# A change to a kernel

A Trainium2 kernel in raw Bass. Each change is traced through the code before it is run; then its result is given, and at the end why.

## The inputs

From the reference program:

~~~python
kernel_name = 'mk_macaron_d1_jaxref_r8_edc369'
_drawn_inputs = setup_inputs
def setup_inputs(seed: int=0):
    np.random.seed(seed)
    _w = jnp.asarray
    def _L0_attn_setup():
        import jax, jax.numpy as jnp
        import numpy as np
        D_MODEL = 128
        NUM_HEADS = 16
        B, S = (1, 512)
        key = jax.random.key(seed)
        kx, kq, kk, kv, ko = jax.random.split(key, 5)
        std = (1.0 / D_MODEL) ** 0.5
        def trunc(k):
            return std * jax.random.truncated_normal(k, -3.0, 3.0, (D_MODEL, D_MODEL), dtype=jnp.float32)
        return {'x': jax.random.normal(kx, (B, S, D_MODEL), dtype=jnp.float32), 'W_Q': trunc(kq), 'W_K': trunc(kk), 'W_V': trunc(kv), 'W_O': trunc(ko)}
    _L0_attn_in = _L0_attn_setup()
    def _L0_ffn_setup():
        import jax, jax.numpy as jnp
        import numpy as np
        NUM_EXPERTS = 8
        TOP_K = 2
        def _swiglu(x, w1, w2, w3):
            return jax.nn.silu(x @ w1) * (x @ w3) @ w2
        key = jax.random.key(seed)
        ks = jax.random.split(key, 9)
        B, S, D, H, E = (1, 128, 128, 128, NUM_EXPERTS)
        std = 0.02
        return {'x': jax.random.normal(ks[0], (B, S, D), jnp.float32), 'router_w': jax.random.normal(ks[1], (D, E), jnp.float32) * std, 'expert_bias': jnp.zeros((E,), jnp.float32), 'w1': jax.random.normal(ks[2], (E, D, H), jnp.float32) * std, 'w2': jax.random.normal(ks[3], (E, H, D), jnp.float32) * std, 'w3': jax.random.normal(ks[4], (E, D, H), jnp.float32) * std, 'sw1': jax.random.normal(ks[5], (D, H), jnp.float32) * std, 'sw2': jax.random.normal(ks[6], (H, D), jnp.float32) * std, 'sw3': jax.random.normal(ks[7], (D, H), jnp.float32) * std}
    _L0_ffn_in = _L0_ffn_setup()
    _d = {'L0_attn_x': _L0_attn_in['x'], 'L0_attn_W_Q': _L0_attn_in['W_Q'], 'L0_attn_W_K': _L0_attn_in['W_K'], 'L0_attn_W_V': _L0_attn_in['W_V'], 'L0_attn_W_O': _L0_attn_in['W_O'], 'L0_ffn_router_w': _L0_ffn_in['router_w'], 'L0_ffn_expert_bias': _L0_ffn_in['expert_bias'], 'L0_ffn_w1': _L0_ffn_in['w1'], 'L0_ffn_w2': _L0_ffn_in['w2'], 'L0_ffn_w3': _L0_ffn_in['w3'], 'L0_ffn_sw1': _L0_ffn_in['sw1'], 'L0_ffn_sw2': _L0_ffn_in['sw2'], 'L0_ffn_sw3': _L0_ffn_in['sw3']}
    _x0 = _d['L0_attn_x']
    _d['L0_attn_x'] = jax.random.normal(jax.random.fold_in(jax.random.key(seed), 1), (32, 256, 128), dtype=_x0.dtype)
    del _x0
    return _d
def setup_inputs(seed=0):
    import zlib
    import numpy as np
    out = dict(_drawn_inputs(seed))
    spreads = {'L0_ffn_expert_bias': (0.0, 0.8)}
    factors = {'L0_ffn_router_w': 8.0,
     'L0_ffn_w1': 8.0,
     'L0_ffn_w2': 8.0,
     'L0_ffn_w3': 8.0,
     'L0_ffn_sw1': 8.0,
     'L0_ffn_sw2': 8.0,
     'L0_ffn_sw3': 8.0}
    for name, (base, spread) in spreads.items():
        noise = np.random.default_rng([zlib.crc32(name.encode()), seed]).standard_normal(out[name].shape)
        drawn = base * np.exp(spread * noise) if base else spread * noise
        out[name] = jnp.asarray(drawn.astype(out[name].dtype))
    for name, factor in factors.items():
        out[name] = (out[name] * factor).astype(out[name].dtype)
    return out
~~~

## The kernel

This version passes the check below. Parts that the changes do not touch are left out, as marked.

~~~python
from contextlib import ExitStack
import concourse.bass as bass
from concourse import mybir
ALU = mybir.AluOpType
ACT = mybir.ActivationFunctionType
AX = mybir.AxisListType
F32 = mybir.dt.float32
F16 = mybir.dt.float16
BF16 = mybir.dt.bfloat16
P = 128
SEQ = 256
TILES = 4
CHUNK = TILES * P
CHUNKS = 32 * SEQ // CHUNK
# ... lines 15 to 23 left out
SCALE = float(HEAD) ** -0.5
UNITS = 4
FAR = 1e30
GATE_PLACES = (0, 0, 0, 0, 0, 1, 2, 2, 2, 4, 6, 8, 10, 12, 14, 16, 18, 20, 21)
GATE_STEPS = GATE_PLACES[-1]
DMA = 16
def run_pairs(eng, chunk):
    chunk(0, 0)
    chunk(1, 1)
    with eng.Fori(1, CHUNKS // 2 - 1) as pair:
        chunk(pair * 2, 0)
        chunk(pair * 2 + 1, 1)
    chunk(CHUNKS - 2, 0)
    chunk(CHUNKS - 1, 1)
def is_first(c):
    return isinstance(c, int) and c == 0
def is_last(c):
    return isinstance(c, int) and c == CHUNKS - 1
def exists(c):
    return not isinstance(c, int) or 0 <= c < CHUNKS
def wait_count(eng, sem, value):
# ... lines 45 to 55 stand in the diff
        nc.vector.bn_aggr(buf["moments"][:, t, :], buf["stats"][:, t, :]).then_inc(step, 1)
def norm_root(pool, nc, c, buf, step, rooted):
    pool.wait_ge(step, (c + 1) * LN_STEPS)
# ... lines 59 to 68 stand in the diff
class WeightPreparation:
    def __init__(self, nc, ctx, consts, w, ffn, attn, bias, router):
        def sb(name, shape, dt):
            return ctx.enter_context(nc.sbuf_tensor(name, shape, dt))
        def sem(name):
            return ctx.enter_context(nc.semaphore(name))
        self.nc, self.consts, self.w = nc, consts, w
# ... lines 76 to 80 left out
        self.loaded = {n: sem(f"{n}_loaded") for n in WEIGHTS}
        self.hi_done = {n: sem(f"{n}_hi_done") for n in WEIGHTS}
        self.lo_done = {n: sem(f"{n}_lo_done") for n in WEIGHTS}
        self.bias_loaded, self.zeroed, self.ident_done = sem("bias_loaded"), sem("zeroed"), sem("ident_done")
        self.pool_tables, self.dve_tables, self.attn_turned = sem("pool_tables"), sem("dve_tables"), sem("attn_turned")
# ... lines 86 to 104 left out
    def pool_consts(self, pool):
        nc, consts = self.nc, self.consts
# ... lines 107 to 112 left out
        nc.gpsimd.memset(consts["eps"][:, :], LN_EPS).then_inc(self.pool_tables, 1)
        nc.gpsimd.memset(consts["power"][:, :], -0.5).then_inc(self.pool_tables, 1)
# ... lines 115 to 119 left out
        nc, consts = self.nc, self.consts
# ... lines 121 to 143 left out
            src = self.view(name)
        self.nc.scalar.activation(self.part(name, "hi"), src, ACT.Copy).then_inc(self.hi_done[name], 1)
    def low(self, eng, engine, name, bank=None):
        eng.wait_ge(self.hi_done[name], 1)
        src = bank[:, :].rearrange("p (i n) -> p i n", n=P) if name == "attn" else self.view(name)
        engine.tensor_tensor(self.part(name, "lo"), src, self.part(name, "hi"),
# ... lines 150 to 156 stand in the diff
        def bank(name):
            return ctx.enter_context(nc.psum_tensor(f"{name}_{phase}", [P, CHUNK], F32))
# ... lines 159 to 173 stand in the diff
        h_hi = [sb(f"h_hi{s}", [P, CHUNK], F16) for s in range(3)]
        h_lo = [sb(f"h_lo{s}", [P, CHUNK], F16) for s in range(3)]
        yt = sb("yt", [P, CHUNK], F32)
        gate_t = [sb(f"gate_t{s}", [2 * EXPERTS, CHUNK], F16) for s in range(2)]
        g = {n: sb(n, [P, TILES, EXPERTS], F32) for n in
             ("shifted", "expd", "score", "biased", "hit", "rank", "first", "rest", "second", "gate")}
        top = {n: sb(n, [P, TILES], F32) for n in ("peak", "total", "inverse", "best1", "who1", "best2", "who2")}
        gate_parts = sb("gate_parts", [P, TILES, 2 * EXPERTS], F16)
        a_bank = [bank(f"a{s}") for s in range(2)]
        b_bank = [bank(f"b{s}") for s in range(2)]
# ... lines 184 to 193 stand in the diff
            sem(n) for n in ("a_done", "b_done", "silu_done", "prod_done", "gate_b_done", "h_done"))
        hhi_done, hlo_done, w2_done, yt_done, y_tok_done, x_added, stored = (
            sem(n) for n in ("hhi_done", "hlo_done", "w2_done", "yt_done", "y_tok_done", "x_added", "stored"))
        block = ctx.enter_context(nc.Block())
        @block.sync
        def _(sp):
            if x_dram is not None:
                src = x_dram.rearrange("(c p) d -> p c d", p=P)
                for c in range(CHUNKS):
# ... lines 203 to 205 left out
                    sp.dma_start(x[:, c * TILES:(c + 1) * TILES, :],
                                 src[:, c * TILES:(c + 1) * TILES, :]).then_inc(x_loaded[c % 2], DMA)
            if out is not None:
                dst = out.rearrange("(c p) d -> p c d", p=P)
                with sp.Fori(0, CHUNKS) as c:
                    sp.wait_ge(x_added, c + 1)
                    sp.dma_start(dst[:, bass.ds(c * TILES, TILES), :],
                                 x[:, bass.ds(c * TILES, TILES), :]).then_inc(stored, DMA)
                sp.wait_ge(stored, CHUNKS * DMA)
# ... lines 215 to 229 stand in the diff
                def wide(v):
                    return v[:, :].unsqueeze(2).to_broadcast([P, TILES, EXPERTS])
                bias = consts["bias"][:, :].unsqueeze(1).to_broadcast([P, TILES, EXPERTS])
                order = consts["order"][:, :].unsqueeze(1).to_broadcast([P, TILES, EXPERTS])
                for step in range(first, last):
                    if step == 0:
                        dve.wait_ge(logits_done, c + 1)
                    elif step == 2:
                        dve.wait_ge(expd_done, c + 1)
                    else:
                        dve.wait_ge(gate_step, c * GATE_STEPS + step)
                    if step == 0:
                        done = nc.vector.tensor_reduce(top["peak"][:, :], logits, AX.X, ALU.max)
                    elif step == 1:
                        done = nc.vector.tensor_tensor(g["shifted"][:, :, :], logits, wide(top["peak"]), ALU.subtract)
                    elif step == 2:
                        done = nc.vector.tensor_reduce(top["total"][:, :], g["expd"][:, :, :], AX.X, ALU.add)
                    elif step == 3:
                        done = nc.vector.reciprocal(top["inverse"][:, :], top["total"][:, :])
                    elif step == 4:
                        done = nc.vector.tensor_tensor(g["score"][:, :, :], g["expd"][:, :, :], wide(top["inverse"]),
                                                       ALU.mult)
                    elif step == 5:
                        done = nc.vector.tensor_tensor(g["biased"][:, :, :], g["score"][:, :, :], bias, ALU.add)
                    elif step == 6:
                        done = nc.vector.tensor_reduce(top["best1"][:, :], g["biased"][:, :, :], AX.X, ALU.max)
                    elif step == 7:
                        done = nc.vector.tensor_tensor(g["hit"][:, :, :], g["biased"][:, :, :], wide(top["best1"]),
                                                       ALU.is_equal)
                    elif step == 8:
                        done = nc.vector.tensor_tensor(g["rank"][:, :, :], g["hit"][:, :, :], order, ALU.mult)
                    elif step == 9:
                        done = nc.vector.tensor_reduce(top["who1"][:, :], g["rank"][:, :, :], AX.X, ALU.max)
                    elif step == 10:
                        done = nc.vector.tensor_tensor(g["first"][:, :, :], g["rank"][:, :, :], wide(top["who1"]),
                                                       ALU.is_equal)
                    elif step == 11:
                        done = nc.vector.scalar_tensor_tensor(g["rest"][:, :, :], g["first"][:, :, :], -FAR,
                                                              g["biased"][:, :, :], ALU.mult, ALU.add)
                    elif step == 12:
                        done = nc.vector.tensor_reduce(top["best2"][:, :], g["rest"][:, :, :], AX.X, ALU.max)
                    elif step == 13:
                        done = nc.vector.tensor_tensor(g["hit"][:, :, :], g["rest"][:, :, :], wide(top["best2"]),
                                                       ALU.is_equal)
                    elif step == 14:
                        done = nc.vector.tensor_tensor(g["rank"][:, :, :], g["hit"][:, :, :], order, ALU.mult)
                    elif step == 15:
                        done = nc.vector.tensor_reduce(top["who2"][:, :], g["rank"][:, :, :], AX.X, ALU.max)
                    elif step == 16:
                        done = nc.vector.tensor_tensor(g["second"][:, :, :], g["rank"][:, :, :], wide(top["who2"]),
                                                       ALU.is_equal)
                    elif step == 17:
                        done = nc.vector.tensor_tensor(g["hit"][:, :, :], g["first"][:, :, :], g["second"][:, :, :],
                                                       ALU.add)
                    elif step == 18:
                        done = nc.vector.tensor_tensor(g["gate"][:, :, :], g["hit"][:, :, :], g["score"][:, :, :],
                                                       ALU.mult)
                    elif step == 19:
# ... lines 288 to 293 left out
            def beside(c, e, place):
                first, last = GATE_PLACES[2 * e + place], GATE_PLACES[2 * e + place + 1]
                if not is_last(c):
                    gates(c + 1, first, last)
# ... lines 298 to 311 left out
                dve.wait_ge(gate_b_done, gated + 1)
                nc.vector.tensor_tensor(h[e % 3][:, :], prod[:, :], gate_bank[:, :], ALU.mult).then_inc(h_done, 1)
            def residual(c):
                dve.wait_ge(y_tok_done, c + 1)
                nc.vector.tensor_tensor(x[:, bass.ds(c * TILES, TILES), :], x[:, bass.ds(c * TILES, TILES), :],
                                        t_bank[:, :].rearrange("p (t d) -> p t d", d=P), ALU.add).then_inc(x_added, 1)
# ... lines 318 to 346 stand in the diff
            run_pairs(dve, chunk)
            if prepare:
                select_heads(nc, consts, prepare.dve_tables)
            residual(CHUNKS - 1)
# ... lines 351 to 364 stand in the diff
                    pairs = ((xt_hi, w["router_hi"]), (xt_hi, w["router_lo"]), (xt_lo, w["router_hi"]))
                    for i, (xs, ws) in enumerate(pairs):
                        last = nc.tensor.matmul(logits[:, t, :], xs[slot][:, tile], ws[:, :],
                                                start=(i == 0), stop=(i == 2))
                last.then_inc(logits_done, 1)
            def turn_gates(c):
                pe.wait_ge(gate_step, (c + 1) * GATE_STEPS)
                for t in range(TILES):
                    last = nc.tensor.transpose(gate_tp[:, t * P:(t + 1) * P], gate_parts[:, t, :],
                                               consts["ident16"][:, :])
                last.then_inc(gate_tp_done, 1)
# ... lines 376 to 383 stand in the diff
                    wait_count(pe, free, n - 1)
                    pairs = ((w[name + "_hi"], xt_hi), (w[name + "_lo"], xt_hi), (w[name + "_hi"], xt_lo))
                    for i, (ws, xs) in enumerate(pairs):
                        last = nc.tensor.matmul(dst[k][:, :], ws[:, e, :], xs[slot][:, :], start=(i == 0), stop=(i == 2))
                    last.then_inc(done, 1)
# ... lines 389 to 394 left out
            def down(c, slot, e):
# ... lines 396 to 398 left out
                if prepare and is_first(c) and e == 0:
# ... lines 400 to 402 left out
                    wait_count(pe, yt_done, c)
                pairs = ((w["w2_hi"], h_hi), (w["w2_lo"], h_hi), (w["w2_hi"], h_lo))
                for i, (ws, hs) in enumerate(pairs):
                    last = nc.tensor.matmul(y_bank[:, :], ws[:, e, :], hs[k][:, :],
                                            start=(e == 0 and i == 0), stop=(e == STEPS - 1 and i == 2))
# ... lines 408 to 429 stand in the diff
                    if e == 4 and not is_first(c):
# ... lines 431 to 437 stand in the diff
            if prepare:
                prepare.turn_attn(pe, y_bank)
                prepare.wait_dve_tables(pe)
            run_pairs(pe, chunk)
            for e in range(STEPS - LAG, STEPS):
                down(CHUNKS - 1, 1, e)
            turn_y(CHUNKS - 1)
# ... lines 445 to 451 stand in the diff
                act.wait_ge(gate_step, c * GATE_STEPS + 2)
                nc.scalar.activation(g["expd"][:, :, :], g["shifted"][:, :, :], ACT.Exp).then_inc(expd_done, 1)
            def take_gates(c, slot):
                act.wait_ge(gate_tp_done, c + 1)
                wait_count(act, gate_b_done, (c - 1) * EXPERTS)
                nc.scalar.activation(gate_t[slot][:, :], gate_tp, ACT.Copy).then_inc(gate_t_done, 1)
# ... lines 458 to 471 left out
            def take_y(c):
                act.wait_ge(w2_done, (c + 1) * STEPS)
                wait_count(act, y_tok_done, c)
                nc.scalar.activation(yt[:, :], y_bank[:, :], ACT.Copy, scale=0.5).then_inc(yt_done, 1)
            def chunk(c, slot):
                for e in range(STEPS):
# ... lines 478 to 497 stand in the diff
            expd(0)
            if prepare:
                prepare.high(act, "attn", y_bank)
            run_pairs(act, chunk)
            split_h(CHUNKS - 1, 1, STEPS - 1)
            take_y(CHUNKS - 1)
        @block.gpsimd
        def _(pool):
            def low_part(c, e):
                n, k = c * STEPS + e, e % 3
                pool.wait_ge(hhi_done, n + 1)
                wait_count(pool, w2_done, n - 2)
                nc.gpsimd.tensor_tensor(h_lo[k][:, :], h[k][:, :], h_hi[k][:, :], ALU.subtract).then_inc(hlo_done, 1)
# ... lines 511 to 525 stand in the diff
    for name, places in (("sel_q_hi", (0, 1)), ("sel_q_lo", (2,)), ("sel_k_hi", (0, 2)), ("sel_k_lo", (1,))):
        table = consts[name][:, :, :].rearrange("p g (j r) -> p g j r", r=ROWS)
        for place in range(ROWS // HEAD):
            dst = table[:, :, :, place * HEAD:(place + 1) * HEAD]
            if place in places:
# ... lines 531 to 534 left out
                            ALU.add).then_inc(done, 1)
PLACES = (((), ("q",), ("k",)), (("o10",), ("o11",), ("Q00",)), (("K00",), ("Q01",), ("K01",)),
          (("m10", "m11"), ("y1",), ()),
          (("z1",), ("Q10",), ("K10",)), (("o00",), ("o01",), ("Q11",)), (("K11",), ("y0",), ("v",)),
          (("m00", "m01"), ("x",), ("z0",)))
# ... lines 540 to 547 stand in the diff
        n = sum(len(jobs_of(t)) for t in range(-2, turn)) + jobs_of(turn).index(name)
# ... lines 549 to 555 stand in the diff
        def bank(name):
            return ctx.enter_context(nc.psum_tensor(f"{name}_at", [P, CHUNK], F32))
# ... lines 558 to 571 stand in the diff
        v_ones = [sb(f"v_ones{s}", [P, TILES, HEADS, ROWS], F32) for s in range(2)]
        neg_max = [sb(f"neg_max{b}", [P, 2, GROUPS, UNITS, ROWS], F16) for b in range(2)]
        probs = [sb(f"probs{s}", [P, 3, CHUNK], F32) for s in range(2)]
        o_t = [sb(f"o_t{s}", [P, UNITS, SEQ], F32) for s in range(2)]
        inv = sb("inv", [P, 2, UNITS, GROUPS], F32)
        y = sb("y", [P, 2, P], F32)
        yt_hi, yt_lo = sb("yt_hi", [P, SEQ], F16), sb("yt_lo", [P, SEQ], F16)
        score_bank = [bank(f"score{s}") for s in range(2)]
        prob_bank = [bank(f"prob{i}") for i in range(3)]
        o_bank = bank("o")
# ... lines 582 to 588 stand in the diff
        st_done, exp_done, masked, pv_done, o_done = (
            sem(n) for n in ("st_done", "exp_done", "masked", "pv_done", "o_done"))
        block = ctx.enter_context(nc.Block())
        def take(eng, c, name):
            k, before = job_at(c, name)
            eng.wait_ge(job_written[k], before + 1)
            return job_bank[k], job_taken[k]
        def wait_taken(eng, c, name):
            k, before = job_at(c, name)
            eng.wait_ge(job_taken[k], before + 1)
        def unit_ahead(c, slot, b, j):
            at = b * UNITS + j + UNITS + 1
            later, at = divmod(at, 2 * UNITS)
            return (c + later, (slot + later) % 2, *divmod(at, UNITS)) if exists(c + later) else None
        def packed(pack, name):
            b, half = int(name[1]), int(name[2])
            return pack[:, 2 * half:2 * half + 2, b * SEQ:(b + 1) * SEQ]
        def unit_rows(j):
# ... lines 607 to 613 stand in the diff
            def begin(c, name):
                k, before = job_at(c, name)
                wait_count(pe, job_taken[k], before)
                return job_bank[k], job_written[k]
            def product(dst, pairs):
                for n, (stationary, moving) in enumerate(pairs):
                    last = nc.tensor.matmul(dst, stationary, moving, start=(n == 0), stop=(n == 2))
                return last
            w_hi, w_lo = w["attn_hi"], w["attn_lo"]
# ... lines 623 to 634 stand in the diff
                                               (w_hi[:, i, :], xt_lo[:, :])))
                elif kind in "QK":
                    m, b, half = kind.lower(), int(name[1]), int(name[2])
                    wait_taken(pe, c, m)
                    dst, done = begin(c, name)
# ... lines 640 to 646 left out
                elif kind == "v":
                    dst, done = begin(c, name)
                    for t in range(TILES):
                        tile = slice(t * P, (t + 1) * P)
                        last = product(dst[:, tile], ((xt_hi[:, tile], w_hi[:, 2, :]), (xt_hi[:, tile], w_lo[:, 2, :]),
                                                      (xt_lo[:, tile], w_hi[:, 2, :])))
# ... lines 653 to 682 left out
            def scores(c, slot, b, j, parts=(0, 1, 2)):
# ... lines 684 to 686 left out
                rows, first = unit_rows(j), b * SEQ
                for i in parts:
# ... lines 689 to 697 left out
                    q0 = first + (0 if i == 0 else P)
                    for h, g in enumerate(groups):
                        last = nc.tensor.matmul(view[:, h, :], q_pack[slot][rows, g, q0:q0 + P],
                                                k_pack[slot][rows, g, first:first + keys], start=False,
                                                stop=(h == len(groups) - 1), skip_group_check=True)
                    last.then_inc(scored, 1)
            def scores_t(c, slot, b, j):
                rows, first = unit_rows(j), b * SEQ
# ... lines 706 to 709 left out
                for i in range(3):
                    wait_count(pe, exp_done, unit * 3 - 2 + i)
                    pe.wait_ge(buffers_set, 1)
                    keys = slice(first, first + P) if i < 2 else slice(first + P, first + SEQ)
                    queries = slice(keys.start, first + SEQ)
                    width = queries.stop - queries.start
                    for h, g in enumerate(range(2 * i, 2 * i + 2) if i < 2 else range(GROUPS)):
                        last = nc.tensor.matmul(prob_bank[i][:, h * width:(h + 1) * width],
                                                k_pack[slot][rows, g, keys], q_pack[slot][rows, g, queries],
# ... lines 719 to 734 left out
            def turn(c, slot):
                for b in range(2):
                    for j in range(UNITS):
                        scores_t(c, slot, b, j)
                        places = PLACES[b * UNITS + j]
                        turn_jobs(job, c, slot, places[0])
# ... lines 741 to 743 left out
                        turn_jobs(job, c, slot, places[1])
                        if j > 0:
                            weigh(c, slot, b, j - 1)
                        elif b == 1:
                            weigh(c, slot, 0, UNITS - 1)
                        elif exists(c - 1):
                            weigh(c - 1, 1 - slot, 1, UNITS - 1)
# ... lines 751 to 757 stand in the diff
            turn_jobs(job, -1, 1, JOBS[-4:])
            scores(0, 0, 1, 0)
            run_pairs(pe, turn)
            weigh(CHUNKS - 1, 1, 1, UNITS - 1)
            turn_jobs(job, CHUNKS, 0, JOBS)
# ... lines 763 to 780 stand in the diff
                    last = nc.vector.tensor_tensor(part[kind + "_lo"][:, :], src[:, :], part[kind + "_hi"][:, :],
                                                   ALU.subtract)
                elif kind == "Q":
                    wait_count(dve, st_done, (c - 1) * 6 * UNITS)
                    last = nc.vector.tensor_copy(packed(q_pack[slot], name),
                                                 src[:, :].rearrange("p (g n) -> p g n", n=SEQ))
                elif kind == "m":
                    first = int(name[1]) * SEQ + int(name[2]) * P
                    q = q_pack[slot][:, :, first:first + P]
                    last = nc.vector.tensor_tensor(q, src[:, :].rearrange("p (g q) -> p g q", q=P), q, ALU.add)
                elif kind == "o":
# ... lines 792 to 795 left out
                    last = nc.vector.tensor_tensor(y[:, t, :].rearrange("p (g j d) -> p j g d", j=UNITS, d=HEAD),
# ... lines 797 to 799 left out
                elif kind == "y":
                    dve.wait_ge(yhi_done, c * 2 + int(name[1]) + 1)
                    last = nc.vector.tensor_tensor(yt_lo[:, :], src[:, 0:SEQ], yt_hi[:, :], ALU.subtract)
                elif kind == "z":
                    rows = x[:, bass.ds(c * TILES + 2 * int(name[1]), 2), :]
                    last = nc.vector.tensor_tensor(rows, rows, src[:, 0:SEQ].rearrange("p (t d) -> p t d", d=P),
# ... lines 806 to 814 left out
            def turn(c, slot):
                for b in range(2):
                    for j in range(UNITS):
                        places = PLACES[b * UNITS + j]
                        turn_jobs(job, c, slot, places[0])
                        ahead = unit_ahead(c, slot, b, j)
                        if ahead:
                            maxima(ahead[0], *ahead[2:], parts=(0, 1))
# ... lines 823 to 831 stand in the diff
                nc.vector.memset(neg_max[s][:, :, :, :, :].rearrange("p a b c d -> p (a b c d)"), 0.0)
                v = v_ones[s][:, :, :, :].rearrange("p t h r -> p (t h) r")
# ... lines 834 to 845 stand in the diff
            turn_jobs(job, -1, 1, JOBS[-4:])
            maxima(0, 1, 0)
            run_pairs(dve, turn)
            turn_jobs(job, CHUNKS, 0, JOBS)
        @block.scalar
        def _(act):
            def job(c, slot, name):
# ... lines 853 to 855 left out
                if kind == "y":
# ... lines 857 to 859 left out
                    elif not is_first(c):
                        wait_taken(act, c - 1, "z1")
                src, done = take(act, c, name)
                if kind == "x":
                    nc.scalar.activation(xt_hi[:, :], src[:, :], ACT.Copy).then_inc(xhi_done, 1)
# ... lines 865 to 869 left out
                elif kind == "v":
                    nc.scalar.activation(v_ones[slot][:, :, :, 0:HEAD],
                                         src[:, :].rearrange("p (t h d) -> p t h d", t=TILES, d=HEAD),
# ... lines 873 to 875 left out
            def exponents(c, b, j):
                unit = c * 2 * UNITS + b * UNITS + j
                for i in range(3):
# ... lines 879 to 881 left out
                    nc.scalar.activation(probs[j % 2][:, i, :], prob_bank[i][:, :], ACT.Exp,
                                         scale=SCALE).then_inc(exp_done, 1)
# ... lines 884 to 887 left out
            def turn(c, slot):
                for b in range(2):
                    for j in range(UNITS):
                        exponents(c, b, j)
                        places = PLACES[b * UNITS + j]
                        turn_jobs(job, c, slot, places[0])
                        turn_jobs(job, c, slot, places[1])
                        if j > 0:
                            take_o(c, b, j - 1)
                        elif b == 1:
                            take_o(c, 0, UNITS - 1)
                        elif exists(c - 1):
# ... lines 900 to 906 stand in the diff
            turn_jobs(job, CHUNKS, 0, JOBS)
        @block.gpsimd
        def _(pool):
            def mask(c, b, j):
                unit = c * 2 * UNITS + b * UNITS + j
# ... lines 912 to 914 left out
                    p = (probs[j % 2][:, 0:2, :].rearrange("p i (h q) -> p (i h) q", q=SEQ)[:, :, 0:P] if i == 0
                         else probs[j % 2][:, 2, :].rearrange("p (h q) -> p h q", q=P))
                    nc.gpsimd.affine_select(out=p, in_=p, compare_op=ALU.is_ge, fill=0.0, base=0,
                                            pattern=[[0, GROUPS], [1, P]], channel_multiplier=-1).then_inc(masked, 1)
            def turn(c, slot):
# ... lines 920 to 929 stand in the diff
    with ExitStack() as ctx:
        def sb(name, shape, dt):
            return ctx.enter_context(nc.sbuf_tensor(name, shape, dt))
        x = sb("x", [P, CHUNKS * TILES, P], F32)
        consts = {
            "ident": sb("ident", [P, P], F32), "ident16": sb("ident16", [P, P], F16),
            "ident_b": sb("ident_b", [P, P], BF16), "causal": sb("causal", [P, P], BF16),
            "bias": sb("bias", [P, EXPERTS], F32), "order": sb("order", [P, EXPERTS], F32),
            "power": sb("power", [P, TILES], F32), "eps": sb("eps", [P, TILES], F32),
            "max_row": sb("max_row", [P, 1], F32),
            "select_gate": sb("select_gate", [2 * EXPERTS, EXPERTS, P], F16),
        }
        for n in ("sel_q_hi", "sel_q_lo", "sel_k_hi", "sel_k_lo"):
            consts[n] = sb(n, [P, GROUPS, P], F16)
        w = {f"{n}_{part}": sb(f"{n}_{part}", [P, STEPS, P], F16)
             for n in ("w1", "w3", "w2") for part in ("hi", "lo")}
        for part in ("hi", "lo"):
            w["router_" + part] = sb("router_" + part, [P, EXPERTS], F16)
            w["attn_" + part] = sb("attn_" + part, [P, 4, P], F16)
        ffn = {"w1": (L0_ffn_sw1, L0_ffn_w1), "w3": (L0_ffn_sw3, L0_ffn_w3), "w2": (L0_ffn_sw2, L0_ffn_w2)}
# ... lines 950 to 960 stand in the diff
def kernel(**inputs):
    import numpy as _np
    import concourse.bacc as _bacc
    from concourse import mybir as _mybir
    from concourse.bass_utils import run_bass_kernel_spmd as _run
# ... lines 966 to 978 left out
~~~

## The check

Each version is built for the chip and then run in the instruction-level simulator with its race detector on. The run must end, and the outputs must be finite and agree with the reference within bounds. A version can fail by a data race, a semaphore race, a deadlock, NaN or inf, wrong values, a read of memory that it has not written, or a refusal by the build. The simulator fills memory that was never written with NaN and refuses most reads of bytes that still belong to an earlier tile.

## Change 1, to the kernel above

~~~diff
--- before.py
+++ after.py
@@ -45,11 +45,14 @@
     if not isinstance(value, int) or value > 0:
         eng.wait_ge(sem, value)
 LN_STEPS = 2 * TILES
-def norm_stats(dve, nc, c, x, buf, step, scaled):
+def chunk_rows(x, c):
+    first = (c - CHUNKS if isinstance(c, int) and c >= CHUNKS else c) * TILES
+    return lambda t: x[:, first + t, :]
+def norm_stats(dve, nc, c, rows, buf, step, scaled):
     base = c * LN_STEPS
     wait_count(dve, scaled, c)
     for t in range(TILES):
-        nc.vector.bn_stats(buf["stats"][:, t, :], x[:, c * TILES + t, :]).then_inc(step, 1)
+        nc.vector.bn_stats(buf["stats"][:, t, :], rows(t)).then_inc(step, 1)
     dve.wait_ge(step, base + TILES)
     nc.vector.memset(buf["spare"][:, :], 0.0)
     for t in range(TILES):
@@ -59,10 +62,10 @@
     nc.gpsimd.tensor_tensor(buf["var_eps"][:, :], buf["moments"][:, :, 1], buf["eps"][:, :], ALU.add).then_inc(rooted, 1)
     pool.wait_ge(rooted, 2 * c + 1)
     nc.gpsimd.tensor_tensor(buf["rstd"][:, :], buf["var_eps"][:, :], buf["power"][:, :], ALU.pow).then_inc(rooted, 1)
-def norm_scale(dve, nc, c, x, buf, rooted, scaled):
+def norm_scale(dve, nc, c, rows, buf, rooted, scaled):
     dve.wait_ge(rooted, 2 * c + 2)
     for t in range(TILES):
-        last = nc.vector.tensor_scalar(buf["xn"][:, t, :], x[:, c * TILES + t, :], buf["moments"][:, t, 0:1],
+        last = nc.vector.tensor_scalar(buf["xn"][:, t, :], rows(t), buf["moments"][:, t, 0:1],
                                        buf["rstd"][:, t:t + 1], ALU.subtract, ALU.mult)
     last.then_inc(scaled, 1)
 WEIGHTS = ("w1", "w3", "w2", "router", "attn")
@@ -150,7 +153,7 @@
                              ALU.subtract).then_inc(self.lo_done[name], 1)
     def wait_split(self, eng, name):
         eng.wait_ge(self.lo_done[name], 1)
-def ffn_phase(nc, x, consts, w, phase, x_dram, out, prepare=None):
+def ffn_phase(nc, x, consts, w, norms, phase, x_dram, out, prepare=None):
     with ExitStack() as ctx:
         def sb(name, shape, dt):
             return ctx.enter_context(nc.sbuf_tensor(f"{name}_{phase}", shape, dt))
@@ -159,15 +162,12 @@
         def sem(name):
             return ctx.enter_context(nc.semaphore(f"{name}_{phase}"))
         ident, select_gate = consts["ident"], consts["select_gate"]
-        buf = {
-            "stats": sb("stats", [P, TILES, 6], F32), "moments": sb("moments", [P, TILES, 2], F32),
-            "rstd": sb("rstd", [P, TILES], F32), "var_eps": sb("var_eps", [P, TILES], F32), "power": consts["power"],
-            "eps": consts["eps"], "spare": sb("spare", [P, 1], F32),
-            "xn": sb("xn", [P, TILES, P], F32),
-        }
-        xn = buf["xn"]
-        xt_hi = [sb(f"xt_hi{s}", [P, CHUNK], F16) for s in range(2)]
-        xt_lo = [sb(f"xt_lo{s}", [P, CHUNK], F16) for s in range(2)]
+        buf, xn = norms, norms["xn"]
+        ln_step, ln_rooted, ln_done = norms["step"], norms["rooted"], norms["done"]
+        xt_hi, xt_lo = norms["xt_hi"], norms["xt_lo"]
+        norm0 = 2 * CHUNKS * phase
+        made = 1 if phase > 0 else 0
+        more = 1 if out is None else 0
         silu = [sb(f"silu{s}", [P, CHUNK], F32) for s in range(2)]
         prod = sb("prod", [P, CHUNK], F32)
         h = [sb(f"h{s}", [P, CHUNK], F32) for s in range(3)]
@@ -184,10 +184,8 @@
         gate_bank, y_bank, t_bank, r_bank = bank("gate_b"), bank("y_b"), bank("t_b"), bank("r_b")
         logits = r_bank[:, 0:TILES * EXPERTS].rearrange("p (t e) -> p t e", e=EXPERTS)
         gate_tp = r_bank[0:2 * EXPERTS, 256:512].bitcast(F16)
-        ln_rooted = sem("ln_rooted")
         x_loaded = [sem(f"x_loaded{s}") for s in range(2)]
-        ln_step, ln_done, xt_done, xhi_done, xlo_done = (
-            sem(n) for n in ("ln_step", "ln_done", "xt_done", "xhi_done", "xlo_done"))
+        xt_done, xhi_done, xlo_done = (sem(n) for n in ("xt_done", "xhi_done", "xlo_done"))
         logits_done, gate_step, expd_done, gate_tp_done, gate_t_done = (
             sem(n) for n in ("logits_done", "gate_step", "expd_done", "gate_tp_done", "gate_t_done"))
         a_done, b_done, silu_done, prod_done, gate_b_done, h_done = (
@@ -215,15 +213,17 @@
         @block.vector
         def _(dve):
             def norm(c, slot):
-                if x_dram is not None:
+                if isinstance(c, int) and c >= CHUNKS:
+                    dve.wait_ge(x_added, c - CHUNKS + 1)
+                elif x_dram is not None:
                     dve.wait_ge(x_loaded[slot], ((c - slot) // 2 + 1) * DMA if isinstance(c, int)
                                 else (c - slot) * (DMA // 2) + DMA)
-                norm_stats(dve, nc, c, x, buf, ln_step, ln_done)
+                norm_stats(dve, nc, norm0 + c, chunk_rows(x, c), buf, ln_step, ln_done)
             def scale(c):
-                wait_count(dve, xt_done, c)
-                norm_scale(dve, nc, c, x, buf, ln_rooted, ln_done)
+                wait_count(dve, xt_done, c - made)
+                norm_scale(dve, nc, norm0 + c, chunk_rows(x, c), buf, ln_rooted, ln_done)
             def split_x(c, slot):
-                dve.wait_ge(xhi_done, c + 1)
+                dve.wait_ge(xhi_done, c + 1 - made)
                 nc.vector.tensor_tensor(xt_lo[slot][:, :], t_bank[:, :], xt_hi[slot][:, :],
                                         ALU.subtract).then_inc(xlo_done, 1)
             def gates(c, first, last):
@@ -318,29 +318,32 @@
             def chunk(c, slot):
                 for e in range(STEPS):
                     swiglu(c, slot, e)
-                    if e == 0 and not is_last(c):
+                    if e == 0 and exists(c + 1 - more):
                         split_x(c + 1, 1 - slot)
-                    if e == 1 and exists(c + 2):
+                    if e == 1 and exists(c + 2 - 2 * more):
                         norm(c + 2, slot)
-                    if e == 3 and exists(c + 2):
+                    if e == 3 and exists(c + 2 - 2 * more):
                         scale(c + 2)
                     if e == 5 and not is_first(c):
                         residual(c - 1)
                     beside(c, e, 1)
             if prepare:
                 prepare.dve_consts(dve)
-            norm(0, 0)
-            scale(0)
+            if not made:
+                norm(0, 0)
+                scale(0)
             if prepare:
                 prepare.low(dve, nc.vector, "router")
                 prepare.low(dve, nc.vector, "w1")
-            split_x(0, 0)
+            if not made:
+                split_x(0, 0)
             if prepare:
                 prepare.low(dve, nc.vector, "w3")
                 dve.wait_ge(prepare.bias_loaded, DMA)
                 prepare.wait_pool_tables(dve)
-            norm(1, 1)
-            scale(1)
+            if not made:
+                norm(1, 1)
+                scale(1)
             gates(0, 0, GATE_STEPS)
             if prepare:
                 prepare.low(dve, nc.vector, "attn", y_bank)
@@ -351,14 +354,14 @@
         @block.tensor
         def _(pe):
             def turn_x(c):
-                pe.wait_ge(ln_done, c + 1)
+                pe.wait_ge(ln_done, norm0 + c + 1)
                 wait_count(pe, x_added, c - 2)
                 for t in range(TILES):
                     last = nc.tensor.transpose(t_bank[:, t * P:(t + 1) * P], xn[:, t, :], ident[:, :])
                 last.then_inc(xt_done, 1)
             def router(c, slot):
-                pe.wait_ge(xhi_done, c + 1)
-                pe.wait_ge(xlo_done, c + 1)
+                wait_count(pe, xhi_done, c + 1 - made)
+                wait_count(pe, xlo_done, c + 1 - made)
                 wait_count(pe, gate_t_done, c)
                 for t in range(TILES):
                     tile = slice(t * P, (t + 1) * P)
@@ -376,8 +379,8 @@
             def up(c, slot, e):
                 n, k = c * STEPS + e, (slot + e) % 2
                 if e == 0:
-                    pe.wait_ge(xhi_done, c + 1)
-                    pe.wait_ge(xlo_done, c + 1)
+                    wait_count(pe, xhi_done, c + 1 - made)
+                    wait_count(pe, xlo_done, c + 1 - made)
                 for dst, name, free, done in ((a_bank, "w1", silu_done, a_done), (b_bank, "w3", prod_done, b_done)):
                     if prepare and is_first(c) and e == 0:
                         prepare.wait_split(pe, name)
@@ -408,22 +411,22 @@
                 last.then_inc(w2_done, 1)
             def turn_y(c):
                 pe.wait_ge(yt_done, c + 1)
-                pe.wait_ge(xlo_done, min(c + 2, CHUNKS) if isinstance(c, int) else c + 2)
+                pe.wait_ge(xlo_done, min(c + 2, CHUNKS + more) - made if isinstance(c, int) else c + 2 - made)
                 for t in range(TILES):
                     last = nc.tensor.transpose(t_bank[:, t * P:(t + 1) * P], yt[:, t * P:(t + 1) * P], ident[:, :])
                 last.then_inc(y_tok_done, 1)
             def chunk(c, slot):
                 for e in range(STEPS):
                     up(c, slot, e)
-                    if e == 0 and not is_last(c):
+                    if e == 0 and exists(c + 1 - more):
                         turn_x(c + 1)
                     if e >= LAG:
                         down(c, slot, e - LAG)
                     elif not is_first(c):
                         down(c - 1, 1 - slot, STEPS - LAG + e)
-                    if e == 0:
+                    if e == (1 if is_first(c) else 0):
                         turn_gates(c)
-                    else:
+                    if e > 0:
                         spread_gate(c, slot, e)
                     if e == 1 and not is_last(c):
                         router(c + 1, 1 - slot)
@@ -431,7 +434,8 @@
                         turn_y(c - 1)
             if prepare:
                 pe.wait_ge(prepare.ident_done, 1)
-            turn_x(0)
+            if not made:
+                turn_x(0)
             if prepare:
                 prepare.wait_split(pe, "router")
             router(0, 0)
@@ -445,7 +449,7 @@
         @block.scalar
         def _(act):
             def split_x(c, slot):
-                act.wait_ge(xt_done, c + 1)
+                act.wait_ge(xt_done, c + 1 - made)
                 wait_count(act, b_done, (c - 1) * STEPS)
                 nc.scalar.activation(xt_hi[slot][:, :], t_bank[:, :], ACT.Copy).then_inc(xhi_done, 1)
             def expd(c):
@@ -478,20 +482,22 @@
                     if e == 3 and not is_first(c):
                         take_y(c - 1)
                     silu_a(c, slot, e)
-                    if e == 0 and not is_last(c):
+                    if e == 0 and exists(c + 1 - more):
                         split_x(c + 1, 1 - slot)
+                    if e == 1 and is_first(c):
+                        take_gates(c, slot)
                     if e > 0:
                         split_h(c, slot, e - 1)
                     elif not is_first(c):
                         split_h(c - 1, 1 - slot, STEPS - 1)
-                    if e == 0:
                         take_gates(c, slot)
                     if e == 3 and not is_last(c):
                         expd(c + 1)
             if prepare:
                 prepare.high(act, "router")
                 prepare.high(act, "w1")
-            split_x(0, 0)
+            if not made:
+                split_x(0, 0)
             if prepare:
                 prepare.high(act, "w3")
                 prepare.high(act, "w2")
@@ -511,15 +517,17 @@
             def chunk(c, slot):
                 for e in range(STEPS):
                     low_part(c, e)
-                    if e == 1 and exists(c + 2):
-                        norm_root(pool, nc, c + 2, buf, ln_step, ln_rooted)
+                    if e == 1 and exists(c + 2 - 2 * more):
+                        norm_root(pool, nc, norm0 + c + 2, buf, ln_step, ln_rooted)
             if prepare:
                 prepare.pool_consts(pool)
                 prepare.wait_pool_tables(pool)
-            norm_root(pool, nc, 0, buf, ln_step, ln_rooted)
+            if not made:
+                norm_root(pool, nc, 0, buf, ln_step, ln_rooted)
             if prepare:
                 prepare.low(pool, nc.gpsimd, "w2")
-            norm_root(pool, nc, 1, buf, ln_step, ln_rooted)
+            if not made:
+                norm_root(pool, nc, 1, buf, ln_step, ln_rooted)
             run_pairs(pool, chunk)
 def select_heads(nc, consts, done):
     ident = consts["ident"][:, :].rearrange("p (g j d) -> p g j d", g=GROUPS, j=UNITS)
@@ -540,8 +548,10 @@
 JOBS = [name for unit in PLACES for place in unit for name in place]
 SHIFT = {n: -2 if n == "x" else -1 if n in ("m00", "m01") or n[0] in "qkQKv" else 1 if n in ("o10", "o11", "y1", "z1")
          else 0 for n in JOBS}
+def has_job(name, c):
+    return exists(c - 1) if name == "x" else exists(c)
 def jobs_of(turn):
-    return [n for n in JOBS if exists(turn - SHIFT[n])]
+    return [n for n in JOBS if has_job(n, turn - SHIFT[n])]
 def job_at(c, name):
     if isinstance(c, int):
         turn = c + SHIFT[name]
@@ -549,7 +559,7 @@
         return n % 2, n // 2
     n = sum(len(jobs_of(t)) for t in range(-2, 1)) + (SHIFT[name] - 1) * len(JOBS) + JOBS.index(name)
     return n % 2, c * (len(JOBS) // 2) + n // 2
-def attention_phase(nc, x, consts, w):
+def attention_phase(nc, x, consts, w, norms):
     with ExitStack() as ctx:
         def sb(name, shape, dt):
             return ctx.enter_context(nc.sbuf_tensor(f"{name}_at", shape, dt))
@@ -558,14 +568,10 @@
         def sem(name):
             return ctx.enter_context(nc.semaphore(f"{name}_at"))
         ident, ident16 = consts["ident"], consts["ident16"]
-        buf = {
-            "stats": sb("stats", [P, TILES, 6], F32), "moments": sb("moments", [P, TILES, 2], F32),
-            "rstd": sb("rstd", [P, TILES], F32), "var_eps": sb("var_eps", [P, TILES], F32), "power": consts["power"],
-            "eps": consts["eps"], "spare": sb("spare", [P, 1], F32),
-            "xn": sb("xn", [P, TILES, P], F32),
-        }
-        xn = buf["xn"]
-        xt_hi, xt_lo = sb("xt_hi", [P, CHUNK], F16), sb("xt_lo", [P, CHUNK], F16)
+        buf, xn = norms, norms["xn"]
+        ln_step, ln_rooted, ln_done = norms["step"], norms["rooted"], norms["done"]
+        norm0 = CHUNKS
+        xt_hi, xt_lo = norms["xt_hi"][0], norms["xt_lo"][0]
         part = {n: sb(n, [P, CHUNK], F16) for n in ("q_hi", "q_lo", "k_hi", "k_lo")}
         q_pack = [sb(f"q_pack{s}", [P, GROUPS, CHUNK], F16) for s in range(2)]
         k_pack = [sb(f"k_pack{s}", [P, GROUPS, CHUNK], F16) for s in range(2)]
@@ -582,7 +588,7 @@
         job_bank = [bank(f"job{s}") for s in range(2)]
         job_written = [sem(f"job_written{s}") for s in range(2)]
         job_taken = [sem(f"job_taken{s}") for s in range(2)]
-        ln_step, ln_rooted, ln_done, buffers_set = (sem(n) for n in ("ln_step", "ln_rooted", "ln_done", "buffers_set"))
+        buffers_set = sem("buffers_set")
         xhi_done, qkhi_done, yhi_done, inv_done = (sem(n) for n in ("xhi_done", "qkhi_done", "yhi_done", "inv_done"))
         mask_begun = sem("mask_begun")
         scored, max_done = sem("scored"), sem("max_done")
@@ -607,7 +613,7 @@
             return slice(ROWS * j, ROWS * (j + 1))
         def turn_jobs(do, c, slot, names):
             for name in names:
-                if exists(c - SHIFT[name]):
+                if has_job(name, c - SHIFT[name]):
                     do(c - SHIFT[name], (slot - SHIFT[name]) % 2, name)
         @block.tensor
         def _(pe):
@@ -623,12 +629,13 @@
             def job(c, slot, name):
                 kind = name[0]
                 if kind == "x":
-                    pe.wait_ge(ln_done, c + 1)
+                    pe.wait_ge(ln_done, norm0 + c + 1)
                     dst, done = begin(c, name)
                     for t in range(TILES):
                         last = nc.tensor.transpose(dst[:, t * P:(t + 1) * P], xn[:, t, :], ident[:, :])
                 elif kind in "qk":
-                    wait_taken(pe, c, "x")
+                    if not is_first(c):
+                        wait_taken(pe, c, "x")
                     dst, done = begin(c, name)
                     i = "qk".index(kind)
                     last = product(dst[:, :], ((w_hi[:, i, :], xt_hi[:, :]), (w_lo[:, i, :], xt_hi[:, :]),
@@ -751,7 +758,6 @@
                         if ahead:
                             scores(*ahead, parts=(2,))
                         turn_jobs(job, c, slot, places[2])
-            turn_jobs(job, -2, 0, ("x",))
             turn_jobs(job, -1, 1, JOBS[:-4])
             for j in range(UNITS):
                 scores(0, 0, 0, j)
@@ -763,18 +769,19 @@
         @block.vector
         def _(dve):
             def norm(c):
-                norm_stats(dve, nc, c, x, buf, ln_step, ln_done)
+                if isinstance(c, int) and c >= CHUNKS:
+                    wait_taken(dve, c - CHUNKS, "z1")
+                norm_stats(dve, nc, norm0 + c, chunk_rows(x, c), buf, ln_step, ln_done)
             def scale(c):
-                if not is_first(c):
-                    wait_taken(dve, c - 1, "x")
-                norm_scale(dve, nc, c, x, buf, ln_rooted, ln_done)
+                wait_taken(dve, c - 1, "x")
+                norm_scale(dve, nc, norm0 + c, chunk_rows(x, c), buf, ln_rooted, ln_done)
             def job(c, slot, name):
                 kind = name[0]
                 if kind in "Kv":
                     return
                 src, done = take(dve, c, name)
                 if kind == "x":
-                    dve.wait_ge(xhi_done, c + 1)
+                    dve.wait_ge(xhi_done, c)
                     last = nc.vector.tensor_tensor(xt_lo[:, :], src[:, :], xt_hi[:, :], ALU.subtract)
                 elif kind in "qk":
                     dve.wait_ge(qkhi_done, c * 2 + (1 if kind == "q" else 2))
@@ -823,9 +830,9 @@
                         turn_jobs(job, c, slot, places[1])
                         if ahead:
                             maxima(ahead[0], *ahead[2:], parts=(2,))
-                        if b == 1 and j == 1 and exists(c + 2):
+                        if b == 1 and j == 1:
                             norm(c + 2)
-                        if b == 1 and j == 2 and exists(c + 2):
+                        if b == 1 and j == 2:
                             scale(c + 2)
                         turn_jobs(job, c, slot, places[2])
             for s in range(2):
@@ -834,12 +841,7 @@
                 nc.vector.memset(v[:, :, HEAD + 1:ROWS], 0.0)
                 last = nc.vector.memset(v[:, :, HEAD:HEAD + 1], 1.0)
             last.then_inc(buffers_set, 1)
-            norm(0)
-            scale(0)
-            turn_jobs(job, -2, 0, ("x",))
             turn_jobs(job, -1, 1, JOBS[:-4])
-            norm(1)
-            scale(1)
             dve.wait_ge(buffers_set, 1)
             for j in range(UNITS):
                 maxima(0, 0, j)
@@ -900,7 +902,6 @@
                             take_o(c - 1, 1, UNITS - 1)
                         turn_jobs(job, c, slot, places[2])
             act.wait_ge(buffers_set, 1)
-            turn_jobs(job, -2, 0, ("x",))
             turn_jobs(job, -1, 1, JOBS)
             run_pairs(act, turn)
             take_o(CHUNKS - 1, 1, UNITS - 1)
@@ -920,10 +921,8 @@
                 for b in range(2):
                     for j in range(UNITS):
                         mask(c, b, j)
-                        if b == 1 and j == 1 and exists(c + 2):
-                            norm_root(pool, nc, c + 2, buf, ln_step, ln_rooted)
-            norm_root(pool, nc, 0, buf, ln_step, ln_rooted)
-            norm_root(pool, nc, 1, buf, ln_step, ln_rooted)
+                        if b == 1 and j == 1:
+                            norm_root(pool, nc, norm0 + c + 2, buf, ln_step, ln_rooted)
             run_pairs(pool, turn)
 def macaron_kernel(nc, L0_attn_x, L0_attn_W_Q, L0_attn_W_K, L0_attn_W_V, L0_attn_W_O, L0_ffn_router_w,
                    L0_ffn_expert_bias, L0_ffn_w1, L0_ffn_w2, L0_ffn_w3, L0_ffn_sw1, L0_ffn_sw2, L0_ffn_sw3, out):
@@ -950,11 +949,21 @@
         attn = {"wq": L0_attn_W_Q, "wk": L0_attn_W_K, "wv": L0_attn_W_V, "wo": L0_attn_W_O}
         x_dram = L0_attn_x.rearrange("b s d -> (b s) d")
         out_dram = out.rearrange("b s d -> (b s) d")
+        norms = {
+            "stats": sb("stats", [P, TILES, 6], F32), "moments": sb("moments", [P, TILES, 2], F32),
+            "rstd": sb("rstd", [P, TILES], F32), "var_eps": sb("var_eps", [P, TILES], F32),
+            "power": consts["power"], "eps": consts["eps"], "spare": sb("spare", [P, 1], F32),
+            "xn": sb("xn", [P, TILES, P], F32),
+            "xt_hi": [sb(f"xt_hi{s}", [P, CHUNK], F16) for s in range(2)],
+            "xt_lo": [sb(f"xt_lo{s}", [P, CHUNK], F16) for s in range(2)],
+        }
+        for n in ("step", "rooted", "done"):
+            norms[n] = ctx.enter_context(nc.semaphore(f"ln_{n}"))
         with ExitStack() as first:
             prepare = WeightPreparation(nc, first, consts, w, ffn, attn, L0_ffn_expert_bias, L0_ffn_router_w)
-            ffn_phase(nc, x, consts, w, 0, x_dram, None, prepare)
-        attention_phase(nc, x, consts, w)
-        ffn_phase(nc, x, consts, w, 1, None, out_dram)
+            ffn_phase(nc, x, consts, w, norms, 0, x_dram, None, prepare)
+        attention_phase(nc, x, consts, w, norms)
+        ffn_phase(nc, x, consts, w, norms, 1, None, out_dram)
 _INS = ['L0_attn_x', 'L0_attn_W_Q', 'L0_attn_W_K', 'L0_attn_W_V', 'L0_attn_W_O', 'L0_ffn_router_w',
         'L0_ffn_expert_bias', 'L0_ffn_w1', 'L0_ffn_w2', 'L0_ffn_w3', 'L0_ffn_sw1', 'L0_ffn_sw2', 'L0_ffn_sw3']
 _OUTS = [((32, 256, 128), 'float32')]
~~~

### Trace

1. Hunks in order. CHUNKS = 8192/512 = 16, TILES = 4, LN_STEPS = 8.
- `chunk_rows`: maps c ≥ 16 back to rows of chunk c−16; `norm_stats` and `norm_scale` take `rows`.
- `ffn_phase`: `stats`, `moments`, `rstd`, `xn`, `xt_hi`, `xt_lo`, `ln_step`, `ln_rooted`, `ln_done` come from the shared `norms`; new `norm0`, `made`, `more`.
- - FFN DVE: `norm` waits `x_added` for c ≥ 16; `xt_done` and `xhi_done` waits drop by `made`; phase 0 runs two extra norms and one extra split; phase 1 skips its prologue norms, scales and split.
- FFN PE: `ln_done` offset; `xhi_done`/`xlo_done` waits shifted; extra `turn_x(16)` into `t_bank`; `turn_gates(0)` moves to e = 1.
- FFN ACT: extra `split_x(16)`; `take_gates(0)` moves to e = 1.
- FFN Pool: `norm_root` offset, extra calls.
- Attention: `has_job` makes "x" exist for c = 1..16; `norm0 = 16`; slot 0 of `xt_hi`/`xt_lo`; prologue norms and x job 0 removed; norms 16, 17 added.
- `macaron_kernel`: allocates `norms` and three semaphores once.

2. Do the shared norm counters line up? Phase 0 (norm0 = 0, more = 1): prologue 0, 1; the loop test `exists(c + 2 - 2 * more)` is `exists(c)`, so c = 0..15 give indices 2..17. After the phase: `ln_step` = 18·8 = 144, `ln_rooted` = 36, `ln_done` = 18. Attention's first norm is `norm(2)`, index 18: `wait_count(dve, scaled, 18)` is met, base = 144, `norm_root` waits 152, then `rooted` ≥ 37. Turns 0..15 give indices 18..33. Phase 1 has `norm0 = 2 * CHUNKS * phase` = 32, first `norm(2)` is 34, last (c = 13) is 47. The Pool conditions equal the DVE conditions in every phase, so 0..47 run without gap or repeat. The prologue `norm_root(pool, nc, 0, ...)` lacks `norm0` but runs only when `made` = 0, where it is 0.

3. Do the extra norms of phase 0 read finished rows? `norm(16)` at c = 14 waits `x_added` ≥ 1 and reads rows 0..3; `norm(17)` waits ≥ 2 and reads rows 4..7. Those residuals ran in chunks 1 and 2. `scale(16)` waits `xt_done` ≥ 16 (`turn_x(15)`, chunk 14, e = 0); `scale(17)` waits ≥ 17, given by `turn_x(16)` at c = 15, e = 0. `xn` then holds norm 17, attention's chunk 1. In the `Fori`, pair = 1..6 gives c = 2..13, so c+2 ≤ 15 and the missing wrap for symbolic c is never needed.

4. `t_bank` in the last trip of phase 0. `turn_x(16)` waits `ln_done` ≥ 17 and `x_added` ≥ 14: `residual(13)` has left the bank. ACT `split_x(16, 0)` waits `xt_done` ≥ 17 and `b_done` ≥ 15·STEPS, the last reader of slot 0 being `up(14, 0, ...)`; `router(14)` ran earlier, in chunk 13. DVE follows on `xhi_done` ≥ 17. `turn_y(14)` waits `xlo_done` ≥ min(16, 17) = 16, one short of split 16? This matches the middle trips: `turn_y(c-1)` in chunk c waits c+1, while `split_x(c+1)` brings the count to c+2. The question is what orders them. PE at e = 1 of chunk 15 has no `router` call, which in middle trips waits `xlo_done` ≥ c+2. Another chain is needed: DVE issues `split_x(16)` after `swiglu(15, 0)` and before `swiglu(15, 1)`; PE's `up(15, e=2)` waits `prod_done` ≥ n−1, that is the product of e = 0 only; `up(15, e=3)` waits the product of e = 1, issued after the split; `turn_y(14)` stands at e = 4.

5. Is that chain a completion order? The Trainium skill, "PSUM — Partial Sum Buffer", states the VectorE queue is strict FIFO, but states in-order completion only for matmuls. The increment of `prod_done` comes from a later DVE instruction than the split's read of `t_bank`; no printed line on DVE waits `xlo_done`. So the order of the split's read against `turn_y(14)`'s write rests on same-engine ordering. In the passing code every `turn_y(c-1)` with a split in that chunk (c = 1..14) had `router(c + 1, ...)` with `pe.wait_ge(xlo_done, c + 1)` at argument c+1 before it. Chunk 15 of phase 0 is the new case lacking it. Re-reading `turn_y(c)`: called as `turn_y(14)`, value min(14+2, 17) = 16, which is split 15 (prologue split 0 gives 1). So step 4's count holds: the wait covers the previous chunk's split, and `turn_y(15)` waits 17. The DVE executes one instruction after another, and the "VectorE: DVE Perf Modes" page of the Trainium skill says the next op does not start until the pipe empties, except that one that is not held starts earlier, while warning this is no fence for data written. Here the earlier access is a read, with further hops in between; ACT's read is covered because DVE waited `xhi_done` ≥ 17. Whether the race detector credits this order is not shown; the suspicion stays open as a possible PSUM race.

6. Phase 1 counts (made = 1). Splits run for c = 1..15, so split c yields count c. ACT `split_x(1)` waits `xt_done` ≥ 1; DVE `xhi_done` ≥ 1; `scale(2)` waits `xt_done` ≥ 1; `router(0)` and `up(0)` wait nothing and read slot 0, written by attention's x job 16. `turn_x(1)` waits `ln_done` ≥ 34, met by norm 33. `turn_y(15)` waits 15, reachable. `turn_y(14)` follows no split in chunk 15. Consistent.

7. Attention jobs. "x" with SHIFT −2 now exists in turns −1..14; turn −2 is empty, matching the removed calls. The symbolic formula in `job_at` sums `jobs_of` over −2..0 and serves turns 1..14 that hold all jobs: "m00" of c = 2 is turn 1; x of c = 15 is turn 13; SHIFT +1 of c = 13 is turn 14, full. The parity shift is applied alike everywhere. DVE waits `xhi_done` ≥ c since job 1 gives the first increment. `scale(2)` waits x job 1, issued in `JOBS[-4:]` of turn −1; `scale(17)` waits x job 16 in turn 14. `norm(16)` waits "z1" of chunk 0, long taken; z0 precedes it. x job 16 waits `ln_done` ≥ 33, from `scale(16)` at turn 14, j = 2, ahead of place j = 3. Overwrite protection of `xt_hi` on ACT lies partly in lines left out.

8. Gates of chunk 0. `turn_gates(0)` now precedes `spread_gate(0, 0, 1)` at e = 1; ACT takes gates after `silu_a(0, 1)`, whose `up` precedes it, and before `split_h(0, 0)`. PE's `down` at e ≥ LAG needs `split_h(0, e−LAG)`; with LAG = 1 this would cycle at e = 1. LAG is left out; 2 or 3 gives no cycle. `router(1)` waits `gate_t_done` ≥ 1, now reachable.

9. Phase boundaries and space. Cross-phase reads of `xt_*` depend on the block exit, as `x` does; its mechanism is not printed. Attention gains 2 KiB per partition; the total cannot be formed.

10. Weighing. No count disagrees and no certain fault appears. The riskiest new access is DVE's `split_x(16, 0)` read of `t_bank` against `turn_y(14)`; it is closed by `wait_count(pe, free, n - 1)` on `prod_done` at e = 3 through DVE order. A pass is slightly likelier than a reported data race there.

Verdict before the run: it passes the check (chance of passing: 57 in 100).

### Result

The version passed the check.

## Why change 1 passed

A near version deadlocked:

~~~text
DeadlockException: Deadlock detected!
simulate(): machine quiescent with 17 timeline(s) still parked — deadlock:
  core 0 I-11061: parked on SemWait { wait: SyncWait { sync_type: semaphore, id: 166, ant_name: Some("xt_done_1"), wait_mode: sem_ge_imm, wait_value: Some(2), wait_reg: None }, receive_overhead_ns: 8 }
  core 0 I-11603: parked on SemWait { wait: SyncWait { sync_type: semaphore, id: 180, ant_name: Some("hhi_done_1"), wait_mode: sem_ge_imm, wait_value: Some(1), wait_reg: None }, receive_overhead_ns: 35 }
[cut]
~~~

From that version to this one:

~~~diff
--- before.py
+++ after.py
@@ -450,5 +450,5 @@
         def _(act):
             def split_x(c, slot):
-                act.wait_ge(xt_done, c + 1)
+                act.wait_ge(xt_done, c + 1 - made)
                 wait_count(act, b_done, (c - 1) * STEPS)
                 nc.scalar.activation(xt_hi[slot][:, :], t_bank[:, :], ACT.Copy).then_inc(xhi_done, 1)
~~~

The change holds because the per-phase semaphores are shifted by `made`. In phase 1 (`made` = 1) `turn_x(0)` and both `split_x(0, 0)` calls are skipped. `xt_done_1` therefore first reaches 1 at `turn_x(1)`, and `turn_x(c)` leaves it at c. ACT's `act.wait_ge(xt_done, c + 1 - made)` asks for 1 at `split_x(1)`, which that transpose supplies. The rule comes from the code: a wait must name a count its producer reaches without output that the waiter issues only after that wait.

The near version kept `act.wait_ge(xt_done, c + 1)`, so `split_x(1)` asked for 2, matching I-11061 parked on `xt_done_1` with value 2. That count needs `turn_x(2)` in chunk 1. PE reaches it only after `router(1)` in chunk 0, which waits `xhi_done` ≥ 1, and only the parked copy increments `xhi_done`. I-11603, parked on `hhi_done_1` ≥ 1, is likely Pool's `low_part(0, 0)`: ACT issues `split_h(0, 0)` at e = 1, behind the parked wait. In the kernel before the change, `c + 1` was right because `turn_x(0)` supplied the first increment.

The other exposed place is DVE's `split_x(16, 0)` reading `t_bank` before `turn_y(14)` writes it. Its printed wait, `xlo_done` ≥ 16, covers only split 15. The order likely comes from PE's `prod_done` wait in `up`, plus DVE queue order. Chip behaviour there: not run.

The trace in hindsight. Step 6 decided it: "ACT `split_x(1)` waits `xt_done` ≥ 1" is the count the near version broke. Step 2's indices 0..47 recount correctly.

Step 7's range also recounts. With turn = c + SHIFT, "x" exists in turns −1..14, the SHIFT −1 jobs end at turn 14 and the SHIFT +1 jobs begin at turn 1, so turns 1..14 hold all jobs, and "m00" of c = 2 is turn 1. No printed count in the trace is wrong.

Step 8 did not have LAG; steps 7 and 9 rested on left-out lines. The pass settles step 5's `t_bank` doubt and those of steps 7 and 8 for the simulator only.

To carry over. When a change skips a phase's first producer call because an earlier phase did that work, recount every wait on that phase's own semaphores on each engine, starting at the first loop trip. A count left one too high can need an increment that lies behind the waiter's own output.
